# A change to a kernel

A Trainium2 kernel in raw Bass. Each change is traced through the code before it is run; then its result is given, and at the end why.

## The inputs

From the reference program:

~~~python
kernel_name = 'mk_adaln_ffn_d1_seqx_r4_8b305b'
~~~

The reference program's inputs, by name, type and shape:

~~~text
x: float32 [128, 64, 1024]
cond_128: float32 [128, 128]
L0_cond_W0: float32 [128, 128]
L0_cond_b0: float32 [128]
L0_cond_W1: float32 [128, 128]
L0_cond_b1: float32 [128]
L0_cond_W2: float32 [128, 8]
L0_cond_b2: float32 [8]
L0_cond_weight: float32 [8, 64, 64, 1]
L0_cond_bias_k: float32 [8, 64]
L0_ffn_base_W: float32 [1024, 1024]
L0_ffn_router_W: float32 [8, 1024]
L0_ffn_lora_A: float32 [8, 1024, 16]
L0_ffn_lora_B: float32 [8, 16, 1024]
~~~

## The kernel

This version passes the check below. Parts that the changes do not touch are left out, as marked.

~~~python
import concourse.bass as bass
from concourse import mybir
from contextlib import ExitStack
def adaln_ffn_kernel(nc, x, params, mix_t, bias_k, base_t, side, lora_b, out):
    f32, f32r = mybir.dt.float32, mybir.dt.float32r
    ALU, ACT, AX = mybir.AluOpType, mybir.ActivationFunctionType, mybir.AxisListType
    B, C, D = x.shape
    P = 128
    PAR = P // C
    NT = B // PAR
    NP = NT // 2
    K = bias_k.shape[0]
    E, R, _ = lora_b.shape
    ER = E * R
    SD = ER + E
    BANK = 512
    HALF = 4
    WP = 2
    NC = D // P
    CP = C // 2
    SCALING = 32 / 16
    TOP = 2
    B11, B21, T3, T1, T2, T4, B22 = range(7)
    BLOCK = HALF * BANK
    SIDE0 = 7 * BLOCK
    WCOLS = SIDE0 + NC * SD
    LEAD = SD
    HEAD = BANK - LEAD
    A11, A12, A22, S3, S2, S1, S4 = range(7)
    x_t = x.rearrange("(t b) c d -> t (b c) d", b=PAR)
    x_rows = x.rearrange("(p b) (c s) d -> p s (b c) d", b=2 * PAR, s=2)
    out_rows = out.rearrange("(p b) (c s) d -> p s (b c) d", b=2 * PAR, s=2)
    bias_dram = nc.dram_tensor("bias_rows", [2, B * CP], f32)
    ctx = ExitStack()
    with ctx:
        def sem(name):
            return ctx.enter_context(nc.semaphore(name))
        top = [16512]
        def place(name, cols, dt=f32, parts=P):
            at = top[0]
            top[0] += -(-cols * 4 // 32) * 32
            return at, nc.alloc_sbuf_tensor_at(name, [parts, cols], dt, offset=at)
        def over(name, cols, at, dt=f32, parts=P):
            return nc.alloc_sbuf_tensor_at(name, [parts, cols], dt, offset=at)
        w_hi_at, w_hi = place("w_hi", WCOLS, f32r)
        w_lo_at, w_lo = place("w_lo", WCOLS, f32r)
        _, lb_hi = place("lb_hi", D, f32r)
        lb_lo_at, lb_lo = place("lb_lo", D, f32r)
# ... lines 49 to 58 left out
        out_at, out_sb = [], []
# ... lines 60 to 70 left out
        _, mid_hi = place("mid_hi", P, f32r)
        _, mid_lo = place("mid_lo", P, f32r)
# ... lines 73 to 91 left out
        earlier = earlier2[:, :].rearrange("p (a b) -> p a b", a=E)
# ... lines 93 to 102 left out
        PCOLS = params.shape[1]
# ... lines 104 to 122 left out
        pa = ctx.enter_context(nc.psum_tensor("pa", [P, 2 * BANK], f32))
        pb = ctx.enter_context(nc.psum_tensor("pb", [P, 2 * BANK], f32))
        pc = ctx.enter_context(nc.psum_tensor("pc", [P, BANK], f32))
        pd = ctx.enter_context(nc.psum_tensor("pd", [P, BANK], f32))
        y_ps = [ctx.enter_context(nc.psum_tensor(f"y_ps{h}", [P, BANK], f32)) for h in range(2)]
# ... lines 128 to 130 left out
        BASE = slice(LEAD, LEAD + BANK)
        SMID = slice(LEAD + BANK, LEAD + BANK + ER)
        SLOG = slice(LEAD + BANK + ER, LEAD + BANK + SD)
        SALL = slice(LEAD + BANK, LEAD + BANK + SD)
# ... lines 135 to 156 left out
        out_stored = [[sem(f"out_stored{k}{s}") for s in range(2)] for k in range(2)]
        mixed, y_ready = sem("mixed"), sem("y_ready")
        p1_mm, p2_mm, p7_mm, p6_mm, p5_mm, p4_mm, p3_mm = (sem(f"p{n}_mm") for n in (1, 2, 7, 6, 5, 4, 3))
        op_mm = {A11: p1_mm, A12: p2_mm, S3: p7_mm, S2: p6_mm, S1: p5_mm, A22: p4_mm, S4: p3_mm}
        c11_mm, c21_mm, a21_mm = sem("c11_mm"), sem("c21_mm"), sem("a21_mm")
        a21_hi_set, a21_lo_set = sem("a21_hi_set"), sem("a21_lo_set")
        b12_hi_set, b12_lo_set = sem("b12_hi_set"), sem("b12_lo_set")
        plain_up, plain_out = sem("plain_up"), sem("plain_out")
        op_hi_set = [sem(f"op_hi_set{n}") for n in range(7)]
        op_lo_set = [sem(f"op_lo_set{n}") for n in range(7)]
        s3_set, s2_set, s1_set, s4_set = sem("s3_set"), sem("s2_set"), sem("s1_set"), sem("s4_set")
        p1_kept, u2_ready = sem("p1_kept"), sem("u2_ready")
        u2_in22, u2_in12, u2_in21 = sem("u2_in22"), sem("u2_in12"), sem("u2_in21")
        route_step, exps_ready, side_b_kept = sem("route_step"), sem("exps_ready"), sem("side_b_kept")
        mid_tr, mid_hi_ready, mid_lo_ready = sem("mid_tr"), sem("mid_hi_ready"), sem("mid_lo_ready")
        up11_mm, up12_mm, up21_mm, up22_mm = (sem(f"up{n}_mm") for n in (11, 12, 21, 22))
        out11_p12, out11_up, out12_done = sem("out11_p12"), sem("out11_up"), sem("out12_done")
        out21_p74, out21_up = sem("out21_p74"), sem("out21_up")
        out12_p5 = sem("out12_p5")
        out22_p7, out22_p5, out22_up = sem("out22_p7"), sem("out22_p5"), sem("out22_up")
        ROUTE = 12
        def first(p):
            return isinstance(p, int) and p == 0
        def last(p):
            return isinstance(p, int) and p == NP - 1
        def plain(p):
            return isinstance(p, int) and p < 2
        def opening(p):
            return isinstance(p, int) and p == 2
        def mixes_after(p):
            return not (isinstance(p, int) and p >= NP - 2)
        def over_pairs(eng, first_pair, second_pair, body):
            first_pair()
            second_pair()
            body(2, 0)
            body(3, 1)
            with eng.Fori(2, NP // 2 - 1) as i:
                for k in range(2):
                    body(i * 2 + k, k)
            for p in range(NP - 2, NP):
                body(p, p % 2)
        def w_piece(blk, n):
            at = blk * BLOCK + n * BLOCK // WP
            return slice(None), slice(at, at + BLOCK // WP)
        def half_block(n):
            return slice(None), slice(n * BLOCK // WP, (n + 1) * BLOCK // WP)
        def w_block(blk):
            return slice(None), slice(blk * BLOCK, (blk + 1) * BLOCK)
        def y_block(h, s):
            at = (2 * h + s) * BANK
            return ya[:, at:at + BANK]
        OPERAND = {A11: y_block(0, 0), A12: y_block(1, 0), S3: y_block(0, 1), A22: y_block(1, 1),
                   S2: s2[:, :], S1: s1[:, :], S4: y_block(1, 0)}
        W_SIDE = (slice(None), slice(SIDE0, WCOLS))
        block = ctx.enter_context(nc.Block())
        @block.sync
        def _(sp):
# ... lines 214 to 225 left out
            def next_x(n):
                for m in range(2):
                    sp.wait_ge(mixed, 4 * n + m - 1)
                    sp.dma_start(x_sb[m][:, :], x_t[2 * n + m, :, :]).then_inc(x_in[m], 16)
            def next_bias(n):
                for m in range(2):
                    sp.wait_ge(y_ready, 4 * n + m - 1)
                    sp.dma_start(bias_sb[m][:, :].rearrange("p (s r) -> p s r", s=2),
                                 bias_dram.rearrange("s (t r) -> t s r", t=NT)[2 * n + m, :, :].partition_broadcast(P)
                                 ).then_inc(bias_in[m], 16)
            def load_residual(p, k):
                for s in range(2):
                    if not (isinstance(p, int) and p < 2):
                        sp.wait_ge(out_stored[k][s], 8 * (p - k))
                    sp.dma_start(out_sb[k][s][:, :], x_rows[p, s, :, :]).then_inc(res_in[k][s], 16)
            next_x(1)
            sp.wait_ge(bias_out, 16)
# ... lines 243 to 247 left out
            def body(p, k):
                store(p - 1, 1 - k)
                if not last(p):
                    load_residual(p + 1, 1 - k)
                if mixes_after(p):
                    next_x(p + 2)
                    next_bias(p + 2)
            def store(p, k):
                if plain(p):
                    sp.wait_ge(plain_out, 4 * p + 2)
                else:
                    sp.wait_ge(out11_up, p - 1)
                    sp.wait_ge(out12_done, p - 1)
                sp.dma_start(out_rows[p, 0, :, :], out_sb[k][0][:, :]).then_inc(out_stored[k][0], 16)
                if plain(p):
                    sp.wait_ge(plain_out, 4 * p + 4)
                else:
                    sp.wait_ge(out21_up, p - 1)
                    sp.wait_ge(out22_up, p - 1)
                sp.dma_start(out_rows[p, 1, :, :], out_sb[k][1][:, :]).then_inc(out_stored[k][1], 16)
            over_pairs(sp, lambda: None, lambda: body(1, 1), body)
            for s, half, done in ((0, 0, out11_up), (1, 0, out21_up), (1, 1, out22_up), (0, 1, out12_done)):
                cols = slice(half * BANK, (half + 1) * BANK)
                sp.wait_ge(done, NP - 2)
                sp.dma_start(out_rows[NP - 1, s, :, cols], out_sb[1][s][:, cols]).then_inc(out_stored[1][s], 16)
            for k in range(2):
                for s in range(2):
                    sp.wait_ge(out_stored[k][s], 16 * (NP // 2) + 16 * k)
        @block.gpsimd
        def _(pool):
            nc.gpsimd.memset(ident[:, :], 0.0).then_inc(zeros_set, 1)
            nc.gpsimd.memset(earlier, 1.0).then_inc(zeros_set, 1)
            pool.wait_ge(zeros_set, 2)
            nc.gpsimd.affine_select(out=ident[:, :], in_=ident[:, :], compare_op=ALU.not_equal, fill=1.0,
                                    base=0, pattern=[[-1, P]], channel_multiplier=1).then_inc(consts_set, 1)
            nc.gpsimd.affine_select(out=earlier, in_=earlier, compare_op=ALU.is_gt, fill=0.0,
                                    base=0, pattern=[[1, E], [-1, E]], channel_multiplier=0).then_inc(consts_set, 1)
            nc.gpsimd.memset(bias_parts[:, :], 0.0).then_inc(zeros_set, 1)
            for m in range(2):
                nc.gpsimd.memset(mix_w[m][:, :], 0.0).then_inc(zeros_set, 1)
            pool.wait_ge(pick_set, 3)
            pool.wait_ge(att_step, 4)
            nc.gpsimd.tensor_tensor(att_spread[:, :].rearrange("j (t k) -> j t k", k=K),
                                    own_tile[:, :].unsqueeze(2).broadcast_to([P, NT, K]),
                                    att_n[:, :].unsqueeze(1).broadcast_to([P, NT, K]), ALU.mult).then_inc(spread_set, 1)
            pool.wait_ge(a_in, 16)
            for n in range(WP):
                nc.gpsimd.tensor_copy(w_hi[w_piece(B11, n)], w_raw[w_piece(T2, n)]).then_inc(w_hi_set[B11], 1)
            for n in range(WP):
                pool.wait_ge(w_hi_set[B11], n + 1)
                nc.gpsimd.tensor_tensor(w_lo[w_piece(B11, n)], w_raw[w_piece(T2, n)],
                                        w_hi[w_piece(B11, n)].bitcast(f32), ALU.subtract).then_inc(w_lo_set[B11], 1)
            def add_to(blk, of, done):
                nc.gpsimd.dma_start(w_raw[w_block(blk)], neg[of][:, :], accum_op=ALU.add).then_inc(done, 16)
            def sum_s3(n):
                pool.wait_ge(y_ready, 4 * n + 2)
                nc.gpsimd.tensor_tensor(y_block(0, 1), y_block(0, 1), y_block(0, 0), ALU.subtract).then_inc(s3_set, 1)
            def sum_s2(n):
                pool.wait_ge(y_ready, 4 * n + 4)
                pool.wait_ge(s3_set, n - 1)
                if opening(n):
                    pool.wait_ge(a21_mm, 2)
                else:
                    pool.wait_ge(op_lo_set[S2], n - 2)
                nc.gpsimd.tensor_tensor(s2[:, :], y_block(0, 1), y_block(1, 1), ALU.add).then_inc(s2_set, 1)
            def sums_s1_s4(n):
                pool.wait_ge(s2_set, n - 1)
                if not opening(n):
                    pool.wait_ge(op_lo_set[S1], n - 2)
                    if not last(n):
                        pool.wait_ge(summed_set, 2 * n + 4)
                nc.gpsimd.tensor_tensor(s1[:, :], s2[:, :], y_block(0, 0), ALU.add).then_inc(s1_set, 1)
                pool.wait_ge(op_lo_set[A12], n + 1)
                nc.gpsimd.tensor_tensor(y_block(1, 0), y_block(1, 0), s2[:, :], ALU.subtract).then_inc(s4_set, 1)
            def add_u2(p, k):
                pool.wait_ge(u2_ready, p - 1)
                pool.wait_ge(out22_p7, p - 1)
                for s, half, done in ((1, 1, u2_in22), (0, 1, u2_in12), (1, 0, u2_in21)):
                    pool.wait_ge(res_in[k][s], 8 * (p - k) + 16)
                    o = out_sb[k][s][:, half * BANK:(half + 1) * BANK]
                    nc.gpsimd.tensor_tensor(o, o, u2[:, :], ALU.add).then_inc(done, 1)
            def first_pair():
                pool.wait_ge(t1_in, 16)
                pool.wait_ge(neg_b11_set, WP)
                add_to(T1, 0, t1_made)
                pool.wait_ge(b12_lo_set, WP)
                pool.wait_ge(neg_b22_set, WP)
                add_to(T3, 1, t3_made)
            def second_pair():
                pool.wait_ge(w_lo_set[B11], WP)
                pool.wait_ge(neg_t3_set, WP)
                add_to(T2, 0, t2_made)
                pool.wait_ge(w_lo_set[B21], WP)
                pool.wait_ge(neg_t2_set, WP)
                add_to(T4, 1, t4_made)
                sum_s3(2)
                sum_s2(2)
                sums_s1_s4(2)
            def body(p, k):
                if not last(p):
                    sum_s3(p + 1)
                add_u2(p, k)
                if not last(p):
                    sum_s2(p + 1)
                    sums_s1_s4(p + 1)
            over_pairs(pool, first_pair, second_pair, body)
        @block.tensor
        def _(pe):
            def keep_warm(times):
                for _ in range(times):
                    nc.tensor.matmul(pb[:, 0:BANK], hot[:, 0:P], hot[:, :], start=True, stop=True)
            pe.wait_ge(hot_set, 1)
            pe.wait_ge(consts_set, 1)
            copies = P // K
            def copied(cols):
                return cols.unsqueeze(1).broadcast_to([P, copies, K])
            def copies_of(to):
                return to.rearrange("p (a k) -> p a k", k=K)
            keep_warm(2)
            pe.wait_ge(params_in, 16)
            nc.tensor.matmul(mlp_ps[1][:, 0:P], w0_sb, cond_t, start=True, stop=True).then_inc(mlp_mm, 1)
            keep_warm(2)
            pe.wait_ge(mlp_act, 1)
            nc.tensor.matmul(mlp_ps[0][:, 0:P], w1_sb, h1[:, :], start=True, stop=True).then_inc(mlp_mm, 1)
            keep_warm(2)
            pe.wait_ge(mlp_act, 2)
# ... lines 374 to 378 left out
            for m in range(2):
                nc.tensor.matmul(copies_of((pa if m else pc)[:, 0:P]), pick_half[:, m * P:(m + 1) * P],
                                 copied(att_n[:, :]), start=True, stop=True).then_inc(att_bc_mm, 1)
            nc.tensor.transpose(mlp_ps[0][0:K, 0:B], att_n[:, :], ident[:, :]).then_inc(att_tr, 1)
            keep_warm(1)
            pe.wait_ge(pick_set, 4)
# ... lines 385 to 390 left out
            def mix_chunk(n, q, j):
                m, h = q % 2, q // 2
                if h == 0 and j == 0:
                    pe.wait_ge(x_in[m], 16 * n + 16)
                    pe.wait_ge(mix_set[m], PAR * n + PAR)
                if j == 0 and not (first(n) and h == 0):
                    pe.wait_ge(y_ready, 4 * n + q - 1)
                c = h * HALF + j
                mm = nc.tensor.matmul(y_ps[q % 2][:, j * P:(j + 1) * P], x_sb[m][:, c * P:(c + 1) * P],
                                      mix_w[m][:, :], start=True, stop=True)
                if j == HALF - 1:
                    mm.then_inc(mixed, 1)
# ... lines 403 to 406 left out
            SPLITS = ((op_hi, w_hi), (op_hi, w_lo), (op_lo, w_hi))
            def wait_operand(o, p):
                count = p - 1 if o in (S3, S2, S1, S4) else p + 1
                pe.wait_ge(op_hi_set[o], count)
                pe.wait_ge(op_lo_set[o], count)
            def wait_block(p, blk, j):
                if opening(p) and j % (HALF // WP) == 0:
                    pe.wait_ge(w_lo_set[blk], j // (HALF // WP) + 1)
            def product(o, blk, to, j, begin):
                at = blk * BLOCK + j * BANK
                for n, (y, w) in enumerate(SPLITS):
                    mm = nc.tensor.matmul(to[:, 0:BANK], y[o][:, j * P:(j + 1) * P], w[:, at:at + BANK],
                                          start=(begin and j == 0 and n == 0), stop=(j == HALF - 1 and n == 2),
                                          skip_group_check=True)
                return mm
            def product_with_side(o, blk, to, j, half, begin):
                at = blk * BLOCK + j * BANK
                side = SIDE0 + (half * HALF + j) * SD
                for n, (y, w) in enumerate(SPLITS):
                    start, stop = (begin and j == 0 and n == 0), (j == HALF - 1 and n == 2)
                    nc.tensor.matmul(to[:, LEAD:BANK], y[o][:, j * P:(j + 1) * P], w[:, at:at + HEAD],
                                     start=start, stop=stop, skip_group_check=True)
                    tail = bass.AP(w[:, :].tensor, at + HEAD, [[WCOLS, P], [side - at - HEAD, 2], [1, SD]])
                    mm = nc.tensor.matmul(to[:, BANK:BANK + 2 * SD].rearrange("p (a n) -> p a n", a=2),
                                          y[o][:, j * P:(j + 1) * P], tail, start=start, stop=stop,
                                          skip_group_check=True)
                return mm
            def plain_splits(hi, lo, j, begin):
                for n, (y, w) in enumerate(((hi, w_hi), (hi, w_lo), (lo, w_hi))):
                    yield (y[:, j * P:(j + 1) * P], w, (begin and j == 0 and n == 0),
                           (not begin and j == HALF - 1 and n == 2))
            def plain_head(y, w, start, stop, blk, to, j):
                at = blk * BLOCK + j * BANK
                nc.tensor.matmul(to[:, LEAD:BANK], y, w[:, at:at + HEAD], start=start, stop=stop,
                                 skip_group_check=True)
            def plain_tail(y, w, start, stop, blk, to, j, half):
                at = blk * BLOCK + j * BANK
                side = SIDE0 + (half * HALF + j) * SD
                tail = bass.AP(w[:, :].tensor, at + HEAD, [[WCOLS, P], [side - at - HEAD, 2], [1, SD]])
                return nc.tensor.matmul(to[:, BANK:BANK + 2 * SD].rearrange("p (a n) -> p a n", a=2), y, tail,
                                        start=start, stop=stop, skip_group_check=True)
            def plain_with_side(hi, lo, blk, to, j, half, begin):
                for y, w, start, stop in plain_splits(hi, lo, j, begin):
                    plain_head(y, w, start, stop, blk, to, j)
                    mm = plain_tail(y, w, start, stop, blk, to, j, half)
                return mm
# ... lines 453 to 473 left out
            def plain_product(hi, lo, high_w, low_w, to, j, begin):
                cols = slice(j * BANK, (j + 1) * BANK)
                for n, (y, w) in enumerate(((hi, high_w), (hi, low_w), (lo, high_w))):
                    mm = nc.tensor.matmul(to[:, 0:BANK], y[:, j * P:(j + 1) * P], w[:, cols],
                                          start=(begin and j == 0 and n == 0), stop=(j == HALF - 1 and n == 2),
                                          skip_group_check=True)
                return mm
            def transpose_mid(t, to=pd):
                pe.wait_ge(route_step, ROUTE * t + ROUTE)
                nc.tensor.transpose(to[:, 0:P], mid[:, :], ident[:, :]).then_inc(mid_tr, 1)
            def wait_mid(t):
                pe.wait_ge(mid_hi_ready, t + 1)
                pe.wait_ge(mid_lo_ready, t + 1)
            def up(half, to, begin, done):
                cols = slice(half * BANK, (half + 1) * BANK)
                for n, (m, w) in enumerate(((mid_hi, lb_hi), (mid_hi, lb_lo), (mid_lo, lb_hi))):
                    mm = nc.tensor.matmul(to[:, :], m[:, :], w[:, cols], start=(begin and n == 0), stop=(n == 2),
                                          skip_group_check=True)
                mm.then_inc(done, 1)
            def plain_up_base(half, to):
                for m, w in ((mid_hi, lb_hi), (mid_hi, lb_lo), (mid_lo, lb_hi)):
                    at = half * BANK
                    nc.tensor.matmul(to[:, LEAD:BANK], m[:, :], w[:, at:at + HEAD], start=False, stop=True,
                                     skip_group_check=True)
                    mm = nc.tensor.matmul(to[:, BANK:BANK + LEAD], m[:, :], w[:, at + HEAD:at + BANK], start=False,
                                          stop=True, skip_group_check=True)
                mm.then_inc(plain_up, 1)
            def plain_pair(p):
# ... lines 502 to 504 left out
                b22 = (w_hi[w_block(B22)], w_lo[w_block(B22)])
                def wait_low(done, j):
                    if first(p) and j % (HALF // WP) == 0:
                        pe.wait_ge(done, j // (HALF // WP) + 1)
                if first(p):
                    first_product()
                    pe.wait_ge(bk_in, 16)
                    pe.wait_ge(bias_set, 2)
                    nc.tensor.matmul(bias_ps, att_t[:, :], bk_sb[:, :], start=True, stop=True).then_inc(bias_mm, 1)
                    for q in range(2, 4):
                        for j in range(HALF):
# ... lines 516 to 549 left out
                for j in range(HALF):
                    wait_low(w_lo_set[B22], j)
                    mm = plain_product(*a12, *b22, pc, j, False)
                    if j == HALF - 1:
# ... lines 554 to 565 left out
                pe.wait_ge(plain_out, 4 * p + 2)
                transpose_mid(2 * p + 1, pc)
                for j in range(HALF):
                    mm = plain_product(*a22, *b22, pd, j, False)
                mm.then_inc(p4_mm, 1)
                wait_mid(2 * p + 1)
                plain_up_base(0, pb)
                up(1, pd, False, plain_up)
            def closing(p):
                wait_operand(A22, p)
                pe.wait_ge(out22_p7, p - 1)
                for j in range(HALF):
                    mm = product_with_side(A22, T4, pb, j, 1, False)
                    if j == HALF - 1:
                        mm.then_inc(p4_mm, 1)
                    if j == 2:
                        pe.wait_ge(u2_ready, p - 1)
                        transpose_mid(2 * p)
                wait_mid(2 * p)
                up(0, pd, True, up11_mm)
                pe.wait_ge(y_ready, 4 * NP)
                up(1, y_ps[1], True, up12_mm)
                wait_operand(S1, p)
                pe.wait_ge(out22_up, p - 2)
                for j in range(HALF):
                    mm = product(S1, T1, pc, j, True)
                    if j == HALF - 1:
                        mm.then_inc(p5_mm, 1)
                    if j == 2:
                        transpose_mid(2 * p + 1, y_ps[0])
                wait_operand(S4, p)
                for j in range(HALF):
                    mm = product(S4, B22, y_ps[1], j, False)
                    if j == HALF - 1:
                        mm.then_inc(p3_mm, 1)
                    if j == 1:
                        wait_mid(2 * p + 1)
                        pe.wait_ge(out11_up, p - 1)
                        up(0, pd, True, up21_mm)
                    if j == 2:
                        pe.wait_ge(out22_p5, p - 1)
                        pe.wait_ge(out12_p5, 1)
                        up(1, pc, True, up22_mm)
            def body(p, k):
                def mixed_in(q, j):
                    if not last(p):
                        mix_chunk(p + 1, q, j)
                wait_operand(A11, p)
                if opening(p):
                    pe.wait_ge(plain_out, 5)
                else:
                    pe.wait_ge(out11_p12, p - 2)
                pe.wait_ge(route_step, 2 * ROUTE * p - ROUTE)
                for j in range(HALF):
                    mm = product_with_side(A11, B11, pa, j, 0, True)
                    if j == HALF - 1:
                        mm.then_inc(p1_mm, 1)
                    mixed_in(0, j)
                    if j == 1 and not opening(p):
                        pe.wait_ge(out11_up, p - 2)
                        transpose_mid(2 * p - 1)
                if not opening(p):
                    wait_mid(2 * p - 1)
                    up(0, pd, True, up21_mm)
                    pe.wait_ge(out12_done, p - 2)
                    up(1, pc, True, up22_mm)
                wait_operand(A12, p)
# ... lines 633 to 654 left out
                else:
                    pe.wait_ge(out21_up, p - 2)
                for j in range(HALF):
                    wait_block(p, T2, j)
# ... lines 659 to 666 left out
                if not opening(p):
                    pe.wait_ge(out22_up, p - 2)
                for j in range(HALF):
                    wait_block(p, T1, j)
# ... lines 671 to 683 left out
                up(0, pd, True, up11_mm)
                wait_operand(S4, p)
                pe.wait_ge(out22_p5, p - 1)
                for j in range(HALF):
                    mm = product(S4, B22, pc, j, False)
                mm.then_inc(p3_mm, 1)
                up(1, pc, False, up12_mm)
            over_pairs(pe, lambda: plain_pair(0), lambda: plain_pair(1), body)
        @block.scalar
        def _(act):
            nc.scalar.activation(warm[:, :], nc.const_aps.tensor(0.0, (P, 1)), ACT.Gelu)
            def take_hi(blk, n):
                nc.scalar.activation(w_hi[w_piece(blk, n)], w_raw[w_piece(T4 if blk == B21 else blk, n)],
                                     ACT.Copy).then_inc(w_hi_set[blk], 1)
            def negate(blk, to, done):
                for n in range(WP):
                    nc.scalar.activation(neg[to][half_block(n)], w_raw[w_piece(blk, n)], ACT.Copy,
                                         scale=-1.0).then_inc(done, 1)
            def place_mix(n, m):
                act.wait_ge(summed_set, 2 * n + m + 1)
                if first(n):
                    act.wait_ge(zeros_set, 5)
                else:
                    act.wait_ge(mixed, 4 * n + m - 1)
                for b in range(PAR):
                    rows = slice(b * C, (b + 1) * C)
                    dst = mix_w[m][rows, :].rearrange("i (s b c) -> i s b c", s=2, b=PAR)
                    nc.scalar.copy(dst[:, :, b, :], summed[m][rows, :].rearrange("i (s c) -> i s c", s=2)
                                   ).then_inc(mix_set[m], 1)
# ... lines 713 to 738 left out
            def first_a11_high(m, done):
                act.wait_ge(y_ready, m + 1)
                cols = (slice(None), slice(None), m, slice(None))
                nc.scalar.activation(op_hi[A11][:, :].rearrange("p (j m r) -> p j m r", j=HALF, m=2)[cols],
                                     y_block(0, 0).rearrange("p (j m r) -> p j m r", j=HALF, m=2)[cols],
                                     ACT.Copy).then_inc(done, 1)
            def keep_biases():
                act.wait_ge(bias_mm, 1)
                nc.scalar.copy(bias_rows[:, :], bias_ps).then_inc(bias_ready, 1)
                act.wait_ge(bias_ready, 1)
                act.dma_start(bias_dram.rearrange("s (b c) -> b s c", b=B),
                              bias_rows[:, :].rearrange("b (s c) -> b s c", s=2)).then_inc(bias_out, 16)
            def split_high(o, p, set_by, count):
                act.wait_ge(set_by, count)
                if o in (S3, S2, S1, S4):
                    if not opening(p):
                        act.wait_ge(op_mm[o], p - 2)
                elif not first(p):
                    act.wait_ge(op_mm[o], p)
                nc.scalar.activation(op_hi[o][:, :], OPERAND[o], ACT.Copy).then_inc(op_hi_set[o], 1)
            def exponents(t):
                act.wait_ge(route_step, ROUTE * t + 2)
                nc.scalar.activation(exps[:, :], logits[:, :], ACT.Exp, bias=neg_max[:, :]).then_inc(exps_ready, 1)
            def split_mid(t, up_done, count, of=pd):
                act.wait_ge(mid_tr, t + 1)
                if up_done is not None:
                    act.wait_ge(up_done, count)
                nc.scalar.activation(mid_hi[:, :], of[:, 0:P], ACT.Copy).then_inc(mid_hi_ready, 1)
            def keep_p1(p):
                act.wait_ge(p1_mm, p + 1)
                if not opening(p):
                    act.wait_ge(u2_ready, p - 2)
                    act.wait_ge(side_b_kept, p - 2)
                nc.scalar.activation(p1[:, :], pa[:, LEAD:LEAD + BANK + SD], ACT.Copy).then_inc(p1_kept, 1)
            def split_a21(p):
                act.wait_ge(y_ready, 4 * p + 2)
                if not first(p):
                    act.wait_ge(a21_mm, p)
                nc.scalar.activation(a21_hi[:, :], y_block(0, 1), ACT.Copy).then_inc(a21_hi_set, 1)
            def first_pair():
# ... lines 779 to 802 left out
                act.wait_ge(lb_in, 16)
                nc.scalar.activation(lb_hi[:, :], lb_raw[:, :], ACT.Copy).then_inc(lb_hi_set, 1)
                exponents(1)
                act.wait_ge(bias_out, 16)
# ... lines 807 to 836 left out
            def body(p, k):
                split_high(S2, p, s2_set, p - 1)
                if opening(p):
                    act.wait_ge(t4_made, 16)
                split_high(S1, p, s1_set, p - 1)
                if not opening(p):
                    split_mid(2 * p - 1, up12_mm, p - 2)
                keep_p1(p)
                split_high(A22, p, y_ready, 4 * p + 4)
                split_high(S4, p, s4_set, p - 1)
                if opening(p):
                    for n in range(WP):
                        take_hi(T4, n)
                exponents(2 * p)
                if not last(p):
                    split_high(A11, p + 1, y_ready, 4 * p + 6)
                    split_high(S3, p + 1, s3_set, p)
                if opening(p):
                    split_mid(2 * p, plain_up, 8)
                else:
                    split_mid(2 * p, up22_mm, p - 2)
                if not last(p):
                    split_high(A12, p + 1, y_ready, 4 * p + 8)
                if mixes_after(p):
                    for m in range(2):
                        place_mix(p + 2, m)
                exponents(2 * p + 1)
            over_pairs(act, first_pair, second_pair, body)
            split_mid(2 * NP - 1, up12_mm, NP - 2, y_ps[0])
        @block.vector
        def _(dve):
            def take_lo(blk, n):
                dve.wait_ge(w_hi_set[blk], n + 1)
                nc.vector.tensor_tensor(w_lo[w_piece(blk, n)], w_raw[w_piece(T4 if blk == B21 else blk, n)],
                                        w_hi[w_piece(blk, n)].bitcast(f32), ALU.subtract).then_inc(w_lo_set[blk], 1)
            def scale_mix(n, m, to):
                dve.wait_ge(summed_set, 2 * n + m)
                nc.vector.tensor_tensor(to[:, :].rearrange("p (c k) -> p c k", k=K),
                                        mix_i[:, :].rearrange("p (c k) -> p c k", k=K),
                                        att_rows[:, bass.ts(2 * n + m, K)].unsqueeze(1).broadcast_to([P, C, K]),
                                        ALU.mult).then_inc(scaled_set, 1)
            def sum_mix(n, m, of):
                dve.wait_ge(scaled_set, 2 * n + m + 1)
                if not first(n):
                    dve.wait_ge(mix_set[m], PAR * n)
                nc.vector.tensor_reduce(summed[m][:, :], of[:, :].rearrange("p (c k) -> p c k", k=K), AX.X,
                                        ALU.add).then_inc(summed_set, 1)
            dve.wait_ge(consts_set, 1)
            nc.vector.tensor_copy(hot[:, :].rearrange("j (b p) -> j b p", b=2 * PAR),
                                  ident[:, 0:2 * PAR].unsqueeze(2).broadcast_to([P, 2 * PAR, P])).then_inc(hot_set, 1)
            nc.vector.tensor_copy(pick_half[:, :].rearrange("j (b p) -> j b p", b=2 * PAR),
                                  ident[:, 0:2 * PAR].unsqueeze(2).broadcast_to([P, 2 * PAR, C])).then_inc(pick_set, 1)
            by_tile = ident[:, :].rearrange("j (t b) -> j t b", b=PAR)
            nc.vector.tensor_reduce(parity2[:, :], by_tile.rearrange("j t b -> j b t"), AX.X, ALU.add
                                    ).then_inc(pick_set, 1)
            nc.vector.tensor_reduce(own_tile[:, :], by_tile, AX.X, ALU.add).then_inc(pick_set, 1)
            dve.wait_ge(pick_set, 2)
            nc.vector.tensor_copy(parity[:, :].rearrange("j (b i) -> j b i", b=PAR),
                                  parity2[:, :].unsqueeze(2).broadcast_to([P, PAR, C])).then_inc(pick_set, 1)
            dve.wait_ge(mlp_mm, 3)
            dve.wait_ge(params_in, 16)
            nc.vector.tensor_tensor(att[:, :], mlp_ps[1][:, 0:K], b2_sb, ALU.add).then_inc(att_step, 1)
            dve.wait_ge(att_step, 1)
            nc.vector.tensor_reduce(att_nm[:, :], att[:, :], AX.X, ALU.max, negate=True).then_inc(att_step, 1)
# ... lines 901 to 914 left out
            def low_side():
                dve.wait_ge(side_hi_set, 1)
                nc.vector.tensor_tensor(w_lo[W_SIDE], w_raw[W_SIDE], w_hi[W_SIDE].bitcast(f32),
                                        ALU.subtract).then_inc(side_lo_set, 1)
            def add_bias(n, q):
# ... lines 920 to 929 left out
                if h == 1 and not first(n):
# ... lines 931 to 933 left out
                    else:
                        dve.wait_ge(op_lo_set[S4], n - 2)
                to = ya[:, 2 * h * BANK:2 * (h + 1) * BANK].rearrange("p (s j m r) -> p j s m r", s=2, j=HALF, m=2)
                nc.vector.tensor_tensor(to[:, :, :, m, :],
                                        y_ps[q % 2][:, :].rearrange("p (j s r) -> p j s r", j=HALF, s=2),
                                        bias_sb[m][:, :].rearrange("p (s r) -> p s r", s=2).unsqueeze(1).broadcast_to(
                                            [P, HALF, 2, C]),
                                        ALU.add).then_inc(y_ready, 1)
            def split_low(o, p):
                if o == A11 and first(p):
                    dve.wait_ge(a11_first_set, 1)
                dve.wait_ge(op_hi_set[o], p - 1 if o in (S3, S2, S1, S4) else p + 1)
                nc.vector.tensor_tensor(op_lo[o][:, :], OPERAND[o], op_hi[o][:, :].bitcast(f32),
                                        ALU.subtract).then_inc(op_lo_set[o], 1)
            def route_logits(t, log):
                nc.vector.tensor_copy(logits[:, :], log).then_inc(route_step, 1)
                dve.wait_ge(route_step, ROUTE * t + 1)
                nc.vector.tensor_reduce(neg_max[:, :], logits[:, :], AX.X, ALU.max, negate=True).then_inc(route_step, 1)
            def route_choice(t):
                other = logits[:, :].unsqueeze(1).broadcast_to([P, E, E])
                own = logits[:, :].unsqueeze(2).broadcast_to([P, E, E])
                nc.vector.tensor_tensor(beats[:, :, 0:E], other, own, ALU.is_gt).then_inc(route_step, 1)
                nc.vector.tensor_tensor(ties, other, own, ALU.is_equal).then_inc(route_step, 1)
                dve.wait_ge(route_step, ROUTE * t + 4)
                nc.vector.tensor_tensor(beats[:, :, E:2 * E], ties, earlier, ALU.mult).then_inc(route_step, 1)
                dve.wait_ge(route_step, ROUTE * t + 5)
                nc.vector.tensor_reduce(rank[:, :], beats, AX.X, ALU.add).then_inc(route_step, 1)
                dve.wait_ge(route_step, ROUTE * t + 6)
                nc.vector.tensor_scalar(chosen[:, :], rank[:, :], float(TOP), None, ALU.is_lt).then_inc(route_step, 1)
            def route_weigh(t, raw):
# ... lines 964 to 966 left out
                dve.wait_ge(route_step, ROUTE * t + 8)
                nc.vector.tensor_reduce(total[:, :], picked[:, :], AX.X, ALU.add).then_inc(route_step, 1)
                dve.wait_ge(route_step, ROUTE * t + 9)
                nc.vector.reciprocal(inv_total[:, :], total[:, :]).then_inc(route_step, 1)
# ... lines 971 to 976 left out
                nc.vector.tensor_tensor(mid[:, :].rearrange("p (e r) -> p e r", e=E),
                                        raw.rearrange("p (e r) -> p e r", e=E),
                                        gate[:, :].unsqueeze(2).broadcast_to([P, E, R]),
                                        ALU.mult).then_inc(route_step, 1)
            def split_mid(t, of=pd):
                dve.wait_ge(mid_hi_ready, t + 1)
                nc.vector.tensor_tensor(mid_lo[:, :], of[:, 0:P], mid_hi[:, :].bitcast(f32),
                                        ALU.subtract).then_inc(mid_lo_ready, 1)
            def add_into(k, s, half, src, done):
                o = out_sb[k][s][:, half * BANK:(half + 1) * BANK]
                nc.vector.tensor_tensor(o, src, o, ALU.add).then_inc(done, 1)
            def finish_out12(p, k):
                dve.wait_ge(up12_mm, p - 1)
                dve.wait_ge(u2_in12, p - 1)
                add_into(k, 0, 1, pc[:, :], out12_done)
            def finish_odd(p, k):
                dve.wait_ge(up21_mm, p - 1)
                dve.wait_ge(out21_p74, p - 1)
                add_into(k, 1, 0, pd[:, :], out21_up)
                dve.wait_ge(up22_mm, p - 1)
                dve.wait_ge(out22_p5, p - 1)
                add_into(k, 1, 1, pc[:, :], out22_up)
            def add_side_b(p):
                dve.wait_ge(p4_mm, p + 1)
                nc.vector.tensor_tensor(side_b[:, :], pb[:, SALL], p1[:, BANK:], ALU.add).then_inc(side_b_kept, 1)
                dve.wait_ge(side_b_kept, p - 1)
                route_logits(2 * p + 1, side_b[:, ER:])
                route_choice(2 * p + 1)
                route_weigh(2 * p + 1, side_b[:, 0:ER])
            def add_p7(p, k):
                dve.wait_ge(p7_mm, p - 1)
                dve.wait_ge(res_in[k][1], 8 * (p - k) + 16)
                add_into(k, 1, 1, pb[:, BASE], out22_p7)
            def make_u2(p):
                dve.wait_ge(p6_mm, p - 1)
                dve.wait_ge(p1_kept, p - 1)
                if opening(p):
                    dve.wait_ge(summed_set, 2 * p + 4)
                else:
                    dve.wait_ge(u2_in21, p - 2)
                nc.vector.tensor_tensor(u2[:, :], pd[:, :], p1[:, 0:BANK], ALU.add).then_inc(u2_ready, 1)
            def add_p12(p, k):
                dve.wait_ge(res_in[k][0], 8 * (p - k) + 16)
                add_into(k, 0, 0, pa[:, BASE], out11_p12)
            def add_p5(p, k):
                dve.wait_ge(p5_mm, p - 1)
                dve.wait_ge(u2_in22, p - 1)
                add_into(k, 1, 1, pc[:, :], out22_p5)
            def add_up11_p74(p, k):
                dve.wait_ge(up11_mm, p - 1)
                dve.wait_ge(out11_p12, p - 1)
                add_into(k, 0, 0, pd[:, :], out11_up)
                dve.wait_ge(u2_in21, p - 1)
                add_into(k, 1, 0, pb[:, BASE], out21_p74)
            def split_a21(p):
                dve.wait_ge(a21_hi_set, p + 1)
                nc.vector.tensor_tensor(a21_lo[:, :], y_block(0, 1), a21_hi[:, :].bitcast(f32),
                                        ALU.subtract).then_inc(a21_lo_set, 1)
            def mix_for(n):
                for m in range(2):
                    scale_mix(n, m, scaled)
                    sum_mix(n, m, scaled)
            def plain_add(p, s):
                dve.wait_ge(res_in[p][s], 16)
                dve.wait_ge(plain_up, 4 * p + 2 * s + 2)
                add_into(p, s, 0, (pb if s else pa)[:, BASE], plain_out)
                add_into(p, s, 1, (pd if s else pc)[:, :], plain_out)
# ... lines 1044 to 1101 left out
                add_bias(2, 0)
                dve.wait_ge(c21_mm, 2)
                route_logits(3, pb[:, SLOG])
                route_choice(3)
                route_weigh(3, pb[:, SMID])
                split_mid(2)
                add_bias(2, 1)
                split_low(A11, 2)
                add_bias(2, 2)
                plain_add(1, 0)
                add_bias(2, 3)
                split_low(S3, 2)
                split_mid(3, pc)
                split_low(A12, 2)
                dve.wait_ge(neg_t2_set, WP)
                for n in range(WP):
                    take_lo(T2, n)
                plain_add(1, 1)
            def closing(p, k):
                add_side_b(p)
                add_up11_p74(p, k)
                split_mid(2 * p + 1, y_ps[0])
                add_p5(p, k)
                dve.wait_ge(u2_in12, p - 1)
                add_into(k, 0, 1, pc[:, :], out12_p5)
                dve.wait_ge(up21_mm, p - 1)
                dve.wait_ge(out21_p74, p - 1)
                add_into(k, 1, 0, pd[:, :], out21_up)
                dve.wait_ge(up22_mm, p - 1)
                dve.wait_ge(out22_p5, p - 1)
                add_into(k, 1, 1, pc[:, :], out22_up)
                dve.wait_ge(p3_mm, p - 1)
                dve.wait_ge(out12_p5, 1)
                add_into(k, 0, 1, y_ps[1][:, :], out12_done)
            def body(p, k):
                mixing = not last(p)
                mixes = mixes_after(p)
                if not opening(p):
                    finish_out12(p - 1, 1 - k)
                split_low(S2, p)
                if not opening(p):
                    split_mid(2 * p - 1)
                split_low(S1, p)
                if mixing:
                    add_bias(p + 1, 0)
                if not opening(p):
                    finish_odd(p - 1, 1 - k)
                split_low(A22, p)
                split_low(S4, p)
                if opening(p):
                    for n in range(WP):
                        take_lo(T4, n)
                if mixes:
                    dve.wait_ge(op_lo_set[S1], p - 1)
                    scale_mix(p + 2, 0, s1)
                    sum_mix(p + 2, 0, s1)
                dve.wait_ge(p2_mm, p + 1)
                route_logits(2 * p, pa[:, SLOG])
                if mixing:
                    add_bias(p + 1, 1)
                route_choice(2 * p)
                route_weigh(2 * p, pa[:, SMID])
                if mixing:
                    split_low(A11, p + 1)
                add_p7(p, k)
                if mixing:
                    add_bias(p + 1, 2)
                    split_low(S3, p + 1)
                if mixes:
                    scale_mix(p + 2, 1, s1)
                    sum_mix(p + 2, 1, s1)
                make_u2(p)
                if mixing:
                    add_bias(p + 1, 3)
                add_p12(p, k)
                split_mid(2 * p)
                if mixing:
                    split_low(A12, p + 1)
                if last(p):
                    closing(p, k)
                else:
                    add_p5(p, k)
                    add_side_b(p)
                    add_up11_p74(p, k)
            over_pairs(dve, first_pair, second_pair, body)
    return nc
def lay_out(np, x, cond_128, L0_cond_W0, L0_cond_b0, L0_cond_W1, L0_cond_b1, L0_cond_W2, L0_cond_b2, L0_cond_weight,
            L0_cond_bias_k, L0_ffn_base_W, L0_ffn_router_W, L0_ffn_lora_A, L0_ffn_lora_B):
    P = 128
    K, C = L0_cond_bias_k.shape
    D = L0_ffn_base_W.shape[0]
# ... lines 1193 to 1197 left out
    return dict(x=x, params=params, mix_t=np.tile(mix.transpose(3, 2, 1, 0).reshape(C, -1), (P // C, 1)),
                bias_k=L0_cond_bias_k.reshape(K, C // 2, 2).transpose(0, 2, 1).reshape(K, C), base_t=base_t,
                side=columns.reshape(D // P, P, -1).transpose(1, 0, 2).reshape(P, -1), lora_b=L0_ffn_lora_B)
def kernel(**inputs):
# ... lines 1202 to 1206 left out
    for name, laid in lay_out(np, **{n: np.asarray(a) for n, a in inputs.items()}).items():
        a = np.ascontiguousarray(laid)
        arrays[f"in_{name}"] = a
        args.append(nc.dram_tensor(f"in_{name}", a.shape, mybir.dt.from_np(a.dtype), kind="ExternalInput").ap())
    shape = inputs['x'].shape
    args.append(nc.dram_tensor("out", shape, mybir.dt.float32, kind="ExternalOutput").ap())
# ... lines 1213 to 1216 left out
~~~

## The check

Each version is built for the chip and then run in the instruction-level simulator with its race detector on. The run must end, and the outputs must be finite and agree with the reference within bounds. A version can fail by a data race, a semaphore race, a deadlock, NaN or inf, wrong values, a read of memory that it has not written, or a refusal by the build. The simulator fills memory that was never written with NaN and refuses most reads of bytes that still belong to an earlier tile.

## Change 1, to the kernel above

~~~diff
--- before.py
+++ after.py
@@ -175,6 +175,7 @@
         out12_p5 = sem("out12_p5")
         out22_p7, out22_p5, out22_up = sem("out22_p7"), sem("out22_p5"), sem("out22_up")
         ROUTE = 12
+        QUARTERS = (slice(0, BANK // 2), slice(BANK // 2, BANK))
         def first(p):
             return isinstance(p, int) and p == 0
         def last(p):
@@ -266,13 +267,17 @@
                     sp.wait_ge(out22_up, p - 1)
                 sp.dma_start(out_rows[p, 1, :, :], out_sb[k][1][:, :]).then_inc(out_stored[k][1], 16)
             over_pairs(sp, lambda: None, lambda: body(1, 1), body)
-            for s, half, done in ((0, 0, out11_up), (1, 0, out21_up), (1, 1, out22_up), (0, 1, out12_done)):
+            for s, half, done in ((0, 0, out11_up), (1, 0, out21_up), (1, 1, out22_up)):
                 cols = slice(half * BANK, (half + 1) * BANK)
                 sp.wait_ge(done, NP - 2)
                 sp.dma_start(out_rows[NP - 1, s, :, cols], out_sb[1][s][:, cols]).then_inc(out_stored[1][s], 16)
-            for k in range(2):
-                for s in range(2):
-                    sp.wait_ge(out_stored[k][s], 16 * (NP // 2) + 16 * k)
+            cols = slice(BANK, BANK + BANK // 2)
+            sp.wait_ge(out12_done, NP - 2)
+            sp.dma_start(out_rows[NP - 1, 0, :, cols], out_sb[1][0][:, cols]).then_inc(out_stored[1][0], 16)
+            for s in range(2):
+                sp.wait_ge(out_stored[0][s], 16 * (NP // 2))
+            sp.wait_ge(out_stored[1][1], 16 * (NP // 2) + 16)
+            sp.wait_ge(out_stored[1][0], 16 * (NP // 2) + 32)
         @block.gpsimd
         def _(pool):
             nc.gpsimd.memset(ident[:, :], 0.0).then_inc(zeros_set, 1)
@@ -593,19 +598,25 @@
                         mm.then_inc(p5_mm, 1)
                     if j == 2:
                         transpose_mid(2 * p + 1, y_ps[0])
+                def p3_passes(j, cols, ends):
+                    at = B22 * BLOCK + j * BANK
+                    for n, (y, w) in enumerate(SPLITS):
+                        mm = nc.tensor.matmul(y_ps[1][:, cols], y[S4][:, j * P:(j + 1) * P],
+                                              w[:, at + cols.start:at + cols.stop], start=False,
+                                              stop=(ends and n == 2), skip_group_check=True)
+                    return mm
                 wait_operand(S4, p)
-                for j in range(HALF):
-                    mm = product(S4, B22, y_ps[1], j, False)
-                    if j == HALF - 1:
-                        mm.then_inc(p3_mm, 1)
-                    if j == 1:
-                        wait_mid(2 * p + 1)
-                        pe.wait_ge(out11_up, p - 1)
-                        up(0, pd, True, up21_mm)
-                    if j == 2:
-                        pe.wait_ge(out22_p5, p - 1)
-                        pe.wait_ge(out12_p5, 1)
-                        up(1, pc, True, up22_mm)
+                p3_passes(0, slice(0, BANK), False)
+                wait_mid(2 * p + 1)
+                pe.wait_ge(out11_up, p - 1)
+                up(0, pd, True, up21_mm)
+                p3_passes(1, slice(0, BANK), False)
+                pe.wait_ge(out22_p5, p - 1)
+                pe.wait_ge(out12_p5, 1)
+                up(1, pc, True, up22_mm)
+                for cols in QUARTERS:
+                    p3_passes(2, cols, False)
+                    p3_passes(3, cols, True).then_inc(p3_mm, 1)
             def body(p, k):
                 def mixed_in(q, j):
                     if not last(p):
@@ -863,6 +874,9 @@
                 exponents(2 * p + 1)
             over_pairs(act, first_pair, second_pair, body)
             split_mid(2 * NP - 1, up12_mm, NP - 2, y_ps[0])
+            cols = slice(BANK + BANK // 2, 2 * BANK)
+            act.wait_ge(out12_done, NP - 1)
+            act.dma_start(out_rows[NP - 1, 0, :, cols], out_sb[1][0][:, cols]).then_inc(out_stored[1][0], 16)
         @block.vector
         def _(dve):
             def take_lo(blk, n):
@@ -1130,9 +1144,11 @@
                 dve.wait_ge(up22_mm, p - 1)
                 dve.wait_ge(out22_p5, p - 1)
                 add_into(k, 1, 1, pc[:, :], out22_up)
-                dve.wait_ge(p3_mm, p - 1)
                 dve.wait_ge(out12_p5, 1)
-                add_into(k, 0, 1, y_ps[1][:, :], out12_done)
+                for n, cols in enumerate(QUARTERS):
+                    dve.wait_ge(p3_mm, p - 1 + n)
+                    o = out_sb[k][0][:, BANK + cols.start:BANK + cols.stop]
+                    nc.vector.tensor_tensor(o, y_ps[1][:, cols], o, ALU.add).then_inc(out12_done, 1)
             def body(p, k):
                 mixing = not last(p)
                 mixes = mixes_after(p)
~~~

### Trace

1. Hunks in order.
- `QUARTERS` is two column slices, 0:256 and 256:512.
- The sync tail keeps three half stores, stores columns 512:768 of `out_sb[1][0]`, and has new final counts.
- In PE `closing`, `p3_passes` replaces `product(S4, B22, y_ps[1], ...)`. `up21` moves after j=0 and `up22` after j=1. j=2 and j=3 run per quarter, with two increments of `p3_mm`.
- The scalar tail adds a DMA of columns 768:1024, incrementing `out_stored[1][0]`.
- In DVE `closing`, the last add becomes two 256-column adds from `y_ps[1]`, each incrementing `out12_done`.

2. Is `p3_mm` counted correctly? `body` runs for p = 2..NP-1. Bodies 2..NP-2 give NP-3 increments through `mm.then_inc(p3_mm, 1)`. Closing at p = NP-1 raises it to NP-2 and then NP-1. DVE waits `p3_mm, p - 1 + n`, which is NP-2 for n=0 and NP-1 for n=1. Each wait therefore names its own quarter's last matmul. The scalar waits `op_mm[S4], p - 2` ask at most NP-3, which the earlier bodies supply. The counts agree.

3. Is `out12_done` counted correctly? `finish_out12` runs at bodies 3..NP-1 for p-1 = 2..NP-2, giving NP-3. The two closing adds give NP-2 and NP-1. Sync waits NP-2 before storing columns 512:768, and scalar waits NP-1 before storing 768:1024. `cols` on sync is `slice(512, 768)`, exactly the first add's bytes. The second add writes 768:1024, disjoint from the sync DMA's read.

4. Do the store totals fit? `out_stored[1][0]` receives 16 for each odd p in 1..NP-3, which is NP/2 - 1 stores. Then come column half 0, quarter 2 and quarter 3: three more. The total is 16(NP/2 + 2) = 16(NP/2) + 32, matching the final wait. `[1][1]` has two final stores, giving 16(NP/2) + 16. `[0][s]` gets NP/2 stores. Can the scalar engine's increment satisfy an earlier wait on `[1][0]`? The last earlier wait is `load_residual(NP-1, 1)`, needing 8(NP-2) = 16(NP/2 - 1). Scalar's DMA follows `out12_done` NP-1, which needs that residual to have arrived through `res_in`. The only later wait takes the full total, so no mixed count can pass it.

5. Does accumulation in `y_ps[1]` survive the column split? `up(1, y_ps[1], True, up12_mm)` opens the bank with start over all 512 columns. Every `p3_passes` has `start=False`, so it adds where bits are set. For quarter 0 at j=2, w columns are `at + 0:at + 256`; for quarter 1, `at + 256:at + 512`. Over both, each j gets its three splits once per column. No start clears the bank in between, and the sum is complete.

6. Does moving `up21` and `up22` make a cycle? `up21` waits for mid 2p+1 and `out11_up` p-1. DVE reaches both through `add_side_b`, `add_up11_p74` and `split_mid(2 * p + 1, y_ps[0])`, which need p4, up11 and the transpose issued during S1. None needs P3. `up22` waits `out22_p5` and `out12_p5`, which need `p5_mm`, `u2_in22`, `u2_in12` and `up12_mm`'s bank untouched. The printed `add_into(k, 0, 1, pc[:, :], out12_p5)` precedes DVE's wait for `up21_mm`. PE issues `up21` without needing that add. No cycle appears. `up22` overwrites `pc` only after both of its readers, and `up21` overwrites `pd` after `out11_up`.

7. May DVE read quarter 0 while PE writes quarter 1? `y_ps` tensors are `[P, BANK]` in f32, 512 × 4 = 2048 bytes, one bank. After the matmul that increments `p3_mm` to NP-2, PE continues at once with `p3_passes(2, slice(256, 512), False)` and `p3_passes(3, ..., True)`: six matmuls into `y_ps[1][:, 256:512]`. There is no wait among them. DVE, released by NP-2, executes `tensor_tensor(o, y_ps[1][:, 0:256], o, ALU.add)` over all 128 partitions, hence all four quadrants of that bank.

8. Does anything order those two? PE would need to wait on the first `out12_done`, or DVE on NP-1; neither line exists for n=0. The Trainium skill's PSUM page states that a TensorE write and a VectorE read of one bank × quadrant raise `PSUM_COLLISION` even at disjoint columns, and that the hardware does not stall. The disjoint bytes therefore give no protection.

9. Could timing keep them apart? Before this add, DVE must read `pc` after `up22_mm`, a 512-column add. In that time PE runs six 256-column matmuls of quarter 0. At 2.4 GHz six such matmuls take about 0.65 µs; by the VectorE page's (N+151)/0.96, the 512-column add takes about 0.69 µs. PE then needs about another 0.65 µs for quarter 1, so DVE's read lands within that time. No semaphore separates them on any schedule.

10. Is this kept apart in the former version? There DVE waited for `p3_mm` after the whole bank's last matmul, and nothing wrote `y_ps[1]` afterwards. The overlap is new.

11. Remaining: the DVE add has one PSUM input and one SBUF input, which is legal. Scalar's DMA reads SBUF and writes DRAM columns no other store covers. `out12_p5` is awaited before the adds. These places hold. Parts of `body`, `add_bias` and `plain_pair` are left out, but closing's lines are printed in full.

12. Counts, accumulation and stores hold. The one fault is the unordered PE write and DVE read in the bank of `y_ps[1]`. The forecast is that the race check reports a PSUM bank conflict there; the residual doubt is whether it judges by bank or only by bytes.

Verdict before the run: it fails with a data race (chance of passing: 17 in 100).

### Result

The version failed with a data race.

~~~text
PsumBankConflict: PSUM bank conflict (core 0): DVE READ(y_ps1) and the earlier PE WRITE(y_ps1) both use PSUM bank 7, partitions 0-31, and nothing orders them: the earlier instruction is PE instruction #5248 and engine DVE is only synchronized with PE instructions through #5242.
Prior Instruction I-2338 :  PE Matmult out=[dt.float32@y_ps1_set+256:[[512, 128], [1, 256]]] in=[dt.float32r@w_hi_49_set+14080:[[15424, 128], [1, 256]], dt.float32r@s4_lo_71_set+384:[[512, 128], [1, 128]]] start_tensor_calc=False stop_tensor_calc=True tile_size=(128, 128) tile_position=(0, 0)  update:S[p3_mm]++1
Current Instruction I-3954 : DVE TensorTensor wait:S[p3_mm]>=30 out=[dt.float32@out_sb10_74_set+512:[[1024, 128], [1, 256]]] in=[dt.float32@y_ps1_set:[[512, 128], [1, 256]], dt.float32@out_sb10_74_set+512:[[1024, 128], [1, 256]]] op=AluOpType.add  update:S[out12_done]++1
~~~

## Trying a fix

Steps 7 and 8 of the trace found this fault. The message's DVE add waits `p3_mm` >= 30 and is synchronized through PE #5242, while PE #5248, a write of `y_ps1` columns 256:512, shares bank 7 with its read of columns 0:256. Quarter 1's last passes need another bank; `y_ps[0]` is free after `wait_mid(2 * p + 1)`.

~~~diff
--- before.py
+++ after.py
@@ -599,9 +599,9 @@
                     if j == 2:
                         transpose_mid(2 * p + 1, y_ps[0])
-                def p3_passes(j, cols, ends):
+                def p3_passes(j, cols, ends, to=y_ps[1], begin=False):
                     at = B22 * BLOCK + j * BANK
                     for n, (y, w) in enumerate(SPLITS):
-                        mm = nc.tensor.matmul(y_ps[1][:, cols], y[S4][:, j * P:(j + 1) * P],
-                                              w[:, at + cols.start:at + cols.stop], start=False,
+                        mm = nc.tensor.matmul(to[:, cols], y[S4][:, j * P:(j + 1) * P],
+                                              w[:, at + cols.start:at + cols.stop], start=(begin and n == 0),
                                               stop=(ends and n == 2), skip_group_check=True)
                     return mm
@@ -611,11 +611,11 @@
                 pe.wait_ge(out11_up, p - 1)
                 up(0, pd, True, up21_mm)
-                p3_passes(1, slice(0, BANK), False)
+                p3_passes(1, slice(0, BANK), True)
                 pe.wait_ge(out22_p5, p - 1)
                 pe.wait_ge(out12_p5, 1)
                 up(1, pc, True, up22_mm)
-                for cols in QUARTERS:
-                    p3_passes(2, cols, False)
-                    p3_passes(3, cols, True).then_inc(p3_mm, 1)
+                for to, cols, begin in ((y_ps[1], QUARTERS[0], False), (y_ps[0], QUARTERS[1], True)):
+                    p3_passes(2, cols, False, to, begin)
+                    p3_passes(3, cols, True, to).then_inc(p3_mm, 1)
             def body(p, k):
                 def mixed_in(q, j):
@@ -1146,8 +1146,12 @@
                 add_into(k, 1, 1, pc[:, :], out22_up)
                 dve.wait_ge(out12_p5, 1)
-                for n, cols in enumerate(QUARTERS):
+                for n, src, cols, done in ((0, y_ps[1], QUARTERS[0], out12_done),
+                                           (0, y_ps[1], QUARTERS[1], out12_p5),
+                                           (1, y_ps[0], QUARTERS[1], out12_done)):
                     dve.wait_ge(p3_mm, p - 1 + n)
+                    if n == 1:
+                        dve.wait_ge(out12_p5, 2)
                     o = out_sb[k][0][:, BANK + cols.start:BANK + cols.stop]
-                    nc.vector.tensor_tensor(o, y_ps[1][:, cols], o, ALU.add).then_inc(out12_done, 1)
+                    nc.vector.tensor_tensor(o, src[:, cols], o, ALU.add).then_inc(done, 1)
             def body(p, k):
                 mixing = not last(p)
~~~

After `p3_mm` reaches NP-2, PE writes only `y_ps[0]`, so both DVE reads of `y_ps[1]` are free of it. Both readers of the transpose in `y_ps[0]` precede `wait_mid`. The partial sum of columns 256:512 is added separately, and `out12_p5` at 2 orders the last add. `out12_done` keeps its counts. The remaining risks are the new accumulation group in `y_ps[0]` and a second fault in the scalar store that the first one hid. Chance of passing: 88 in 100.

The patched version passed the check.

The run confirms that the patched version passes with the quarters' last passes in separate banks; it was not run on a chip. The patch cures the fault and keeps the overlap and both stores, at the price of a third DVE add. "Quarter 1's last passes need another bank" is too strong: a PE wait on the first `out12_done` would also order them. The changed `stop` flag at j=1 was not tested alone.

## Why change 1 failed

The deciding rule is on the Trainium skill's PSUM page: a TensorE write and a VectorE read of one bank × quadrant collide even at disjoint columns, so a semaphore, another bank or another quadrant must separate them. Before the change, DVE waited for the whole bank's last P3 matmul. On a chip, the harm comes when the two accesses coincide: `PSUM_COLLISION`, with wrong data read. On-chip timing was not run.

The trace in hindsight. The forecast was right, for the right cause. Steps 7 and 8 decided it, and they hold: six matmuls follow without a wait, and nothing orders them with DVE's first add. The recounts hold with NP = 32: `p3_mm` 30 then 31, `out12_done` 30 then 31, and `out_stored[1][0]` 15 plus 3 stores, 288.

Step 9's 0.65 and 0.69 µs are estimates: they apply skill-page formulas to f32r matmuls and to an add with a PSUM source, so the claim that the read lands in quarter 1's time is a guess. The verdict does not need it. Step 6 is wrong to list `up12_mm`'s bank untouched among the needs of `out22_p5` and `out12_p5`: both adds read `pc`, while `up12` writes `y_ps[1]`; they follow `up12_mm` through `p5_mm` and through the scalar engine's `split_mid`. No cycle arises from that. The result settles the doubt in step 12: the checker judges by bank and partitions, not by bytes. The patched version passed with the first add still free to run beside quarter 1's matmuls, now in different banks.

To carry over. When a PSUM result is cut into column pieces so that one engine reads the first while TensorE still writes the next, check that the pieces lie in different banks (or quadrants) or that a semaphore orders the accesses; disjoint columns of one bank do not suffice.
